# A change to a kernel

A Trainium2 kernel in Tile for eight cores. Each change is traced through the code before it is run; then its result is given, and at the end why.

## The inputs

From the reference program:

~~~python
kernel_name = 'mk_seq_postln_d1_jaxref_r8_e8b795'
~~~

The reference program's inputs, by name, type and shape, before any split over the cores:

~~~text
L0_attn_x: bfloat16 [4, 1024, 128]
L0_attn_Wqa: bfloat16 [128, 64]
L0_attn_Wqb: bfloat16 [64, 128]
L0_attn_Wkva: bfloat16 [128, 32]
L0_attn_Wkvb: bfloat16 [32, 64]
L0_attn_Wout: bfloat16 [128, 128]
L0_attn_bout: bfloat16 [128]
L0_ffn_Wqkv: bfloat16 [6, 128, 3072]
L0_ffn_q_scale: bfloat16 [6, 64]
L0_ffn_k_scale: bfloat16 [6, 64]
L0_ffn_Wo: bfloat16 [6, 1024, 128]
L0_ffn_ln_g: bfloat16 [6, 128]
L0_ffn_ln_b: bfloat16 [6, 128]
L0_ffn_W1: bfloat16 [6, 128, 682]
L0_ffn_b1: bfloat16 [6, 682]
L0_ffn_W2: bfloat16 [6, 341, 128]
L0_ffn_b2: bfloat16 [6, 128]
~~~

## The kernel

This version passes the check below.

~~~python
import numpy as np
import ml_dtypes
import concourse.bass as bass
from concourse import mybir
bf = mybir.dt.bfloat16
f32 = mybir.dt.float32
AF = mybir.ActivationFunctionType
ALU = mybir.AluOpType
AX = mybir.AxisListType
PSUM = bass.MemoryType.PSUM
NEG = -30000.0
DEPTH = 6
def input_shard_spec():
    return {
        "L0_attn_Wqb": (None, "hbm"),
        "L0_attn_Wkvb": (None, "hbm"),
        "L0_attn_Wout": ("hbm", None),
    }
def _bf(a):
    return np.ascontiguousarray(np.asarray(a, np.float32).astype(ml_dtypes.bfloat16))
def _tables():
    t = {}
    t["ident"] = _bf(np.eye(128))
    t["identf"] = np.eye(128).astype(np.float32)
    cen = np.eye(128) - 1.0 / 128
    t["cen"] = _bf(cen)
    t["cenf"] = cen.astype(np.float32)
    t["mean"] = _bf(np.full((128, 128), 1.0 / 128))
    j = np.arange(32)
    inv = 1.0 / 10000.0 ** (2 * j / 64.0)
    base = (2 * j + 0.4 * 64) / (1.4 * 64)
    def rot(theta, sc=1.0):
        m = np.zeros((128, 128))
        for hp in range(2):
            a = 64 * hp + j
            b = a + 32
            m[a, a] = np.cos(theta) * sc
            m[b, a] = -np.sin(theta) * sc
            m[b, b] = np.cos(theta) * sc
            m[a, b] = np.sin(theta) * sc
        return m
    R = np.zeros((128, 32, 128))
    for p in range(32):
        R[:, p, :] = rot(inv * p)
    t["R"] = _bf(R)
    sel = np.zeros((128, 16, 128))
    for k in range(16):
        sel[2 * k, k, :64] = 1
        sel[2 * k + 1, k, 64:] = 1
    t["sel"] = _bf(sel)
    t["M"] = _bf(rot(-32.0 * inv, base**2))
    p = np.arange(32)
    b4 = np.tile(base, 4)[:, None]
    t["sqk"] = np.stack([b4 ** (p / 16.0), b4 ** (-p / 16.0)], 1).astype(np.float32)
    jj, ii = np.meshgrid(np.arange(32), np.arange(32), indexing="ij")
    own = np.where(jj <= ii, 0.0, NEG)
    prv = np.where(jj >= ii, 0.0, NEG)
    col = np.concatenate([prv, own, prv, own], 0)
    m = np.concatenate([col, col], 1)
    m0 = m.copy()
    m0[0:32, 0:32] = NEG
    t["mask2"] = _bf(np.stack([m0, m]))
    kk, qq = np.meshgrid(np.arange(128), np.arange(128), indexing="ij")
    t["causal"] = _bf(np.where(kk <= qq, 0.0, NEG))
    hs = np.zeros((128, 2))
    hs[:64, 0] = 1
    hs[64:, 1] = 1
    t["hsel"] = hs.astype(np.float32)
    invf = 1.0 / 10000.0 ** (np.arange(0, 8, 2) / 8.0)
    fr = np.outer(np.arange(1024), invf)
    c = np.zeros((80, 1024))
    s = np.zeros((80, 1024))
    for r in range(80):
        c[r] = np.cos(fr[:, (r % 8) // 2])
        s[r] = np.sin(fr[:, (r % 8) // 2])
    t["ropec"] = _bf(c)
    t["ropes"] = _bf(s)
    fl = np.zeros((4, 128, 2), np.float32)
    fl[1:, :, 0] = 1.0
    fl[0, :, 1] = NEG
    o = {"flag": fl, "R": t["R"], "sel": t["sel"]}
    o["rope"] = _bf(np.concatenate([c, s], 1))
    o["tb"] = np.ascontiguousarray(np.concatenate([t["ident"], t["causal"], t["cen"], t["M"], t["mask2"][1], t["mean"][:, :1], _bf(hs)], 1))
    o["tf"] = np.ascontiguousarray(
        np.concatenate([t["identf"], t["cenf"], t["sqk"].reshape(128, 64), t["hsel"]], 1).astype(np.float32)
    )
    return o
def kernel(tc, ins, outs):
    nc = tc.nc
    T = {k: nc.inline_tensor(v, name="tab_" + k) for k, v in _tables().items()}
    pid = nc.partition_id()
    seg = pid % 4
    quad = (pid // 4) * 2
    prev = (pid + 7) % 8
    X = ins["L0_attn_x"]
    out = outs[0]
    from contextlib import ExitStack
    with ExitStack() as st:
        cp = st.enter_context(tc.tile_pool(name="const", bufs=1))
        wp = st.enter_context(tc.tile_pool(name="work", bufs=2))
        sp = st.enter_context(tc.tile_pool(name="state", bufs=1))
        lp_ = st.enter_context(tc.tile_pool(name="layer", bufs=2))
        stage1 = ExitStack()
        pbig = stage1.enter_context(tc.tile_pool(name="pbig", bufs=3, space=PSUM))
        psml = stage1.enter_context(tc.tile_pool(name="psml", bufs=2, space=PSUM))
        pstr = []
        def bank(u, shape, dt=f32):
            if not pstr:
                return small(shape, dt)
            return pstr[u].tile(list(shape), dt, tag=f"ps{u}", name=f"ps{u}")
        def big(shape=(128, 1024), dt=f32):
            return pbig.tile(list(shape), dt, tag="big", name="big")
        def small(shape, dt=f32):
            return psml.tile(list(shape), dt, tag="small", name="small")
        def ctile(name, shape, dt=bf, src=None, eng=None):
            t = cp.tile(list(shape), dt, name=name)
            if src is not None:
                (eng or nc.sync).dma_start(out=t[:], in_=src)
            return t
        xB = wp.tile([128, 8, 128], bf, tag="VY", name="xB")
        nc.sync.dma_start(out=xB[:], in_=X[bass.ds(pid // 2, 1)].rearrange("o (c p) d -> p (o c) d", p=128))
        xg = wp.tile([128, 4, 128], bf, tag="PT2", name="xg", bufs=3)
        for j in range(2):
            nc.scalar.dma_start(
                out=xg[:, 2 * j : 2 * j + 2, :],
                in_=X.rearrange("b (g i p) d -> (b g) p i d", i=2, p=128)[bass.ds(pid + 8 * j, 1)].rearrange("o p i d -> p (o i) d"),
            )
        TBW = 128 * 4 + 64 + 1 + 2
        tb = ctile("tb", (128, TBW), src=T["tb"][:, :], eng=nc.scalar)
        ident, causal, cen, M = (tb[:, 128 * i : 128 * i + 128] for i in range(4))
        mask, meanc, hselb = tb[:, 512:576], tb[:, 576:577], tb[:, 577:579]
        WA = cp.tile([128, 96], bf, name="WA")
        nc.sync.dma_start(out=WA[:, 0:64], in_=ins["L0_attn_Wqa"][:, :])
        nc.scalar.dma_start(out=WA[:, 64:96], in_=ins["L0_attn_Wkva"][:, :])
        WB = cp.tile([96, 64], bf, name="WB")
        nc.sync.dma_start(out=WB[0:64, :], in_=ins["L0_attn_Wqb"][:, :])
        nc.scalar.dma_start(out=WB[64:96, 0:32], in_=ins["L0_attn_Wkvb"][:, :])
        rope = wp.tile([80, 2, 1024], bf, tag="aT", name="rope")
        nc.sync.dma_start(out=rope[:], in_=T["rope"].rearrange("p (a b) -> p a b", a=2))
        ropec, ropes = rope[:, 0, :], rope[:, 1, :]
        Wout = ctile("Wout", (64, 128), src=ins["L0_attn_Wout"][:, :], eng=nc.scalar)
        flag = cp.tile([128, 2], f32, name="flag")
        nc.sync.dma_start(out=flag[:], in_=T["flag"][bass.ds(seg, 1)].rearrange("o p f -> (o p) f"))
        prow = cp.tile([31, 128], bf, name="prow")
        nc.gpsimd.dma_start(out=prow[0:6, :], in_=ins["L0_ffn_ln_g"][:, :])
        nc.gpsimd.dma_start(out=prow[6:12, :], in_=ins["L0_ffn_ln_b"][:, :])
        nc.gpsimd.dma_start(out=prow[12:18, :], in_=ins["L0_ffn_b2"][:, :])
        for i, nm in ((18, "L0_ffn_q_scale"), (24, "L0_ffn_k_scale")):
            nc.gpsimd.dma_start(out=prow[i : i + 6, 0:64], in_=ins[nm][:, :])
            nc.gpsimd.dma_start(out=prow[i : i + 6, 64:128], in_=ins[nm][:, :])
        nc.gpsimd.dma_start(out=prow[30:31, :], in_=ins["L0_attn_bout"][:].unsqueeze(0))
        qsb = cp.tile([128, 12, 64], bf, name="qsb")
        nc.gpsimd.dma_start(out=qsb[:, 0:6, :], in_=ins["L0_ffn_q_scale"][:, :].unsqueeze(0).to_broadcast([128, 6, 64]))
        nc.gpsimd.dma_start(out=qsb[:, 6:12, :], in_=ins["L0_ffn_k_scale"][:, :].unsqueeze(0).to_broadcast([128, 6, 64]))
        tf = cp.tile([128, 322], f32, name="tf")
        identf, cenf, hsel = tf[:, 0:128], tf[:, 128:256], tf[:, 320:322]
        sqk = tf[:, 256:320].rearrange("p (a i) -> p a i", a=2)
        sel = cp.tile([128, 16, 128], bf, name="sel")
        mask0 = cp.tile([128, 64], bf, name="mask0")
        nc.vector.tensor_copy(mask0[:], mask)
        nc.vector.tensor_scalar(mask0[0:32, 0:32], mask[0:32, 0:32], flag[0:32, 1:2], None, ALU.add)
        Wl, Wol, W1l, W1g, W2l = {}, {}, {}, {}, {}
        b1r = cp.tile([6, DEPTH, 128], bf, name="b1r")
        nc.gpsimd.memset(b1r[:], 0.0)
        R = ctile("R", (128, 32, 128))
        def load_layer(l):
            w = lp_.tile([128, 3072], bf, tag="Wqkv", name="Wqkv")
            wo = lp_.tile([128, 8, 128], bf, tag="Wo", name="Wo")
            w1 = lp_.tile([128, 6, 128], bf, tag="W1", name="W1")
            w2 = lp_.tile([128, 3, 128], bf, tag="W2", name="W2")
            Wl[l], Wol[l], W1l[l], W2l[l] = w, wo, w1, w2
            W1g[l] = lp_.tile([128, 6, 128], bf, tag="W1g", name="W1g")
            wv = w1[:].rearrange("p (h i) c -> p h (i c)", h=2)
            nc.gpsimd.memset(wv[:, :, 341:384], 0.0)
            nc.gpsimd.memset(w2[64:128, 2, :], 0.0)
            nc.sync.dma_start(out=w[:], in_=ins["L0_ffn_Wqkv"][l])
            nc.sync.dma_start(out=wv[:, :, 0:341], in_=ins["L0_ffn_W1"][l].rearrange("p (h c) -> p h c", h=2))
            nc.sync.dma_start(out=wo[:], in_=ins["L0_ffn_Wo"][l].rearrange("(t p) d -> p t d", p=128))
            W2 = ins["L0_ffn_W2"][l]
            nc.sync.dma_start(out=w2[:, 0:2, :], in_=W2[0:256].rearrange("(i p) d -> p i d", p=128))
            nc.sync.dma_start(out=w2[0:85, 2, :], in_=W2[256:341])
        def late_loads():
            nc.gpsimd.dma_start(out=tf[:], in_=T["tf"][:, :])
            b1 = ins["L0_ffn_b1"]
            for hf in range(2):
                o = 341 * hf
                nc.gpsimd.dma_start(out=b1r[3 * hf : 3 * hf + 2, :, :], in_=b1[:, o : o + 256].rearrange("l (i c) -> i l c", i=2))
                nc.gpsimd.dma_start(out=b1r[3 * hf + 2 : 3 * hf + 3, :, 0:85], in_=b1[:, o + 256 : o + 341].unsqueeze(0))
            nc.gpsimd.dma_start(out=sel[:], in_=T["sel"][:, :, :])
            load_layer(0)
            nc.sync.dma_start(out=R[:], in_=T["R"][:, :, :])
            load_layer(1)
        early = [sp.tile([128, 4096], bf, name=f"recy{i}") for i in range(2)]
        recy = [t[:].rearrange("p (r a f) -> p r a f", r=8, a=4) for t in early]
        rech = [[sp.tile([128, 8, 48], bf, name=f"rech{j}_{k}") for k in range(2)] for j in range(2)]
        reck = [[sp.tile([128, 8, 256], bf, name=f"reck{j}_{k}") for k in range(2)] for j in range(2)]
        recp = [[sp.tile([128, 8, 16], bf, name=f"recp{j}_{k}") for k in range(2)] for j in range(2)]
        recf = [t[:, 1024 * k : 1024 * k + 1024].rearrange("p (r f) -> p r f", r=8) for t in early for k in range(2)]
        allrec = early + [r for g in (rech, reck, recp) for h in g for r in h]
        cc = st.enter_context(
            tc.collective(replica_groups=[list(range(8))], shared_outs=[r[:] for r in allrec], sems=42)
        )
        free_sems = list(cc.sems)
        def bcast(rec, src):
            sem = free_sems.pop()
            pat = "R p a f -> S p R a f" if len(rec.shape) == 4 else "R p f -> S p R f"
            cc.remote_dma_broadcast_einops(rec[:], src, remote_sem=sem, repeat=pat)
            cc.wait_inc(sem, 16, acquire=[rec[:]])
        WQ = cp.tile([96, 80], bf, name="WQ")
        WR = cp.tile([96, 80], bf, name="WR")
        nc.vector.memset(WQ[:], 0.0)
        nc.vector.memset(WR[:], 0.0)
        nc.vector.tensor_copy(WQ[0:64, 0:64], WB[0:64, :])
        wk = WB[64:96, 0:32].rearrange("p (g d v) -> p g d v", g=2, v=2)
        nc.vector.tensor_copy(WQ[64:96, 64:80].rearrange("p (g d) -> p g d", g=2), wk[:, :, :, 0])
        WV = cp.tile([96, 16], bf, name="WV")
        nc.vector.tensor_copy(WV[64:96, :].rearrange("p (g d) -> p g d", g=2), wk[:, :, :, 1])
        wq2 = WQ[:].rearrange("p (i two) -> p i two", two=2)
        wr2 = WR[:].rearrange("p (i two) -> p i two", two=2)
        nc.vector.tensor_scalar(wr2[:, :, 0], wq2[:, :, 1], -1.0, None, ALU.mult)
        nc.vector.tensor_copy(wr2[:, :, 1], wq2[:, :, 0])
        xT = cp.tile([128, 8, 128], bf, name="xT")
        xp = big((128, 8, 128), bf)
        for c in range(8):
            nc.tensor.transpose(xp[:, c, :], xB[:, c, :], ident)
        nc.vector.tensor_copy(xT[:], xp[:])
        xsegT = cp.tile([128, 4, 128], bf, name="xsegT")
        xgp = small((128, 4, 128), bf)
        for c in range(4):
            nc.tensor.transpose(xgp[:, c, :], xg[:, c, :], ident)
        nc.vector.tensor_copy(xsegT[:], xgp[:])
        xTf = xT[:].rearrange("p a b -> p (a b)")
        ap_ = big((96, 1024))
        for i in range(2):
            nc.tensor.matmul(ap_[:, 512 * i : 512 * i + 512], WA[:], xTf[:, 512 * i : 512 * i + 512], start=True, stop=True)
        AT = wp.tile([96, 1024], bf, tag="VY", name="AT")
        nc.scalar.activation(AT[:], ap_[:], AF.Copy)
        qkp = big((80, 1024))
        qkr = big((80, 1024))
        for i in range(2):
            nc.tensor.matmul(qkp[:, 512 * i : 512 * i + 512], WQ[:], AT[:, 512 * i : 512 * i + 512], start=True, stop=True)
            nc.tensor.matmul(qkr[:, 512 * i : 512 * i + 512], WR[:], AT[:, 512 * i : 512 * i + 512], start=True, stop=True)
        t1 = wp.tile([80, 1024], bf, tag="V", name="t1")
        t2 = wp.tile([80, 1024], bf, tag="VY", name="t2")
        qk = wp.tile([80, 1024], bf, tag="aT", name="qk")
        nc.vector.tensor_tensor(t1[:], qkp[:], ropec, ALU.mult)
        nc.vector.tensor_tensor(t2[:], qkr[:], ropes, ALU.mult)
        nc.vector.tensor_tensor(qk[:], t1[:], t2[:], ALU.add)
        KZ = wp.tile([64, 4, 1024], bf, tag="QK1", name="KZ")
        nc.gpsimd.memset(KZ[:], 0.0)
        for g in range(2):
            for a in range(4):
                r = 32 * g + 8 * a
                (nc.sync if a % 2 else nc.scalar).dma_start(out=KZ[r : r + 8, a, :], in_=qk[64 + 8 * g : 72 + 8 * g, :])
        Vx = cp.tile([128, 8, 2, 9], bf, name="Vx")
        nc.vector.memset(Vx[:], 1.0)
        vps = small((128, 8, 16))
        for c in range(8):
            nc.tensor.matmul(vps[:, c, :], AT[64:96, 128 * c : 128 * c + 128], WV[64:96, :], start=True, stop=True)
        nc.vector.tensor_copy(Vx[:, :, :, 0:8], vps[:].rearrange("p c (g d) -> p c g d", g=2))
        late_loads()
        ppsum = small((128, 31), bf)
        nc.tensor.transpose(ppsum[:], prow[:], ident[0:31, 0:31])
        pc = cp.tile([128, 31], f32, name="pc")
        nc.vector.tensor_copy(pc[:], ppsum[:])
        pcb = cp.tile([128, 31], bf, name="pcb")
        nc.vector.tensor_copy(pcb[:], ppsum[:])
        def clampsmall(t, n):
            m = wp.tile([128, 768], f32, tag="sq", name="clm", bufs=1)
            nc.vector.tensor_tensor(m[:, :n], t, t, ALU.mult)
            nc.vector.tensor_scalar(m[:, :n], m[:, :n], 1e-30, 1e-15, ALU.is_lt, ALU.mult)
            nc.vector.tensor_tensor(t, t, m[:, :n], ALU.add)
        clampsmall(pc[:, 18:30], 12)
        clampsmall(qsb[:].rearrange("p a b -> p (a b)"), 768)
        nw = cp.tile([128, 12], f32, name="nw")
        nc.vector.tensor_tensor(nw[:], pc[:, 18:30], pc[:, 18:30], ALU.mult)
        nc.vector.reciprocal(nw[:], nw[:])
        nsel = cp.tile([128, 12, 2], bf, name="nsel")
        for hp in range(2):
            nc.vector.tensor_scalar(nsel[:, :, hp], nw[:], hsel[:, hp : hp + 1], None, ALU.mult)
        mhalf = cp.tile([128, 128], f32, name="mhalf")
        nc.gpsimd.memset(mhalf[:], -0.5)
        ones = cp.tile([128, 64], bf, name="ones")
        nc.gpsimd.memset(ones[:], 1.0)
        bias = cp.tile([128, DEPTH, 6], f32, name="bias")
        rbT = [cp.tile([128, 256], bf, name=f"rbT{j}") for j in range(2)]
        liT = [cp.tile([128, 128], bf, name=f"liT{j}") for j in range(2)]
        for t in rbT + liT:
            nc.gpsimd.memset(t[:], 0.0)
        def prep_layer(l):
            W = Wl[l]
            for i, o in ((l, 0), (6 + l, 1024)):
                v = W[:, o : o + 1024].rearrange("p (h d) -> p h d", d=64)
                nc.gpsimd.tensor_tensor(v, v, qsb[:, i, :].unsqueeze(1).to_broadcast([128, 16, 64]), ALU.mult)
            bp = bank(0, (128, 6))
            nc.tensor.matmul(bp[:], b1r[:, l, :], ident[0:6, 0:6], start=True, stop=False, skip_group_check=True)
            for i in range(6):
                nc.tensor.matmul(
                    bp[:, i : i + 1], W1l[l][:, i, :], pcb[:, 6 + l : 7 + l], start=False, stop=True, skip_group_check=True
                )
            nc.vector.tensor_copy(bias[:, l, :], bp[:])
            nc.gpsimd.tensor_scalar(
                W1g[l][:].rearrange("p a b -> p (a b)"), W1l[l][:].rearrange("p a b -> p (a b)"), pc[:, l : l + 1], None, ALU.mult
            )
        linv1 = sp.tile([128, 8, 8], f32, name="linv1")
        ymsg = [sp.tile([128, 4, 128], bf, name=f"ymsg{i}") for i in range(2)]
        for s in (1, 0):
            for hf in range(4):
                c = 2 * hf + s
                O = small((128, 8, 9))
                for kc in range(c + 1):
                    S = big((128, 2, 4, 128))
                    diag = kc == c
                    if diag:
                        for g in range(2):
                            nc.tensor.matmul(
                                S[:, g], ident, causal.unsqueeze(1).to_broadcast([128, 4, 128]),
                                start=True, stop=False, skip_group_check=True,
                            )
                    for a in range(4):
                        for g in range(2):
                            nc.tensor.matmul(
                                S[:, g, a, :], KZ[32 * g : 32 * g + 32, a, 128 * kc : 128 * kc + 128],
                                qk[32 * g : 32 * g + 32, 128 * c : 128 * c + 128],
                                start=not diag, stop=True, skip_group_check=True,
                            )
                    PT = wp.tile([128, 8, 128], bf, tag="PT2", name="PT1", bufs=3)
                    nc.scalar.activation(
                        PT[:].rearrange("p a b -> p (a b)"), S[:].rearrange("p g a b -> p (g a b)"), AF.Exp, scale=8.0**-0.5
                    )
                    for h in range(8):
                        nc.tensor.matmul(
                            O[:, h, :], PT[:, h, :], Vx[:, kc, h // 4, :],
                            start=(kc == 0 and h == 0), stop=(kc == c), skip_group_check=True,
                        )
                nc.vector.reciprocal(linv1[:, c, :], O[:, :, 8])
                at = wp.tile([128, 64], bf, tag="at1", name="at1")
                nc.vector.tensor_tensor(
                    at[:].rearrange("p (h d) -> p h d", d=8), O[:, :, 0:8],
                    linv1[:, c, :].unsqueeze(2).to_broadcast([128, 8, 8]), ALU.mult,
                )
                atp = small((64, 128), bf)
                nc.tensor.transpose(atp[:], at[:], ident)
                ats = wp.tile([64, 128], bf, tag="ats1", name="ats1")
                nc.vector.tensor_copy(ats[:], atp[:])
                yp = small((128, 128))
                nc.tensor.matmul(yp[:], Wout[:], ats[:], start=True, stop=True)
                nc.vector.tensor_copy(ymsg[s][:, hf, :], yp[:])
            bcast(recy[s], ymsg[s][:])
            if s == 1:
                prep_layer(0)
        stage1.close()
        for u in range(2):
            pstr.append(st.enter_context(tc.tile_pool(name=f"pstr{u}", bufs=4, space=PSUM)))
        def layernorm(u, out_ap, xc, m):
            n = 128 * m
            sq = wp.tile([128, 256], bf, tag="fsq", name="fsq")
            nc.scalar.activation(sq[:, :n], xc[:], AF.Square)
            xcs = wp.tile([128, 256], f32, tag="xcs", name="xcs")
            nc.scalar.activation(xcs[:, :n], xc[:], AF.Copy)
            yield 0.5
            vp = bank(u, (128, m))
            for i in range(m):
                nc.tensor.matmul(vp[:, i : i + 1], sq[:, 128 * i : 128 * i + 128], meanc, start=True, stop=True)
            yield 0.25
            v = wp.tile([128, 2], f32, tag="rv", name="rv")
            nc.vector.tensor_scalar(v[:, :m], vp[:], 1e-5, None, ALU.add)
            yield 0.25
            r = wp.tile([128, 2], f32, tag="rr", name="rr")
            nc.gpsimd.tensor_tensor(r[:, :m], v[:, :m], mhalf[:, 0:m], ALU.pow)
            yield 0.9
            rB = bank(u, (128, n))
            for i in range(m):
                nc.tensor.transpose(rB[:, 128 * i : 128 * i + 128], r[:, i : i + 1].to_broadcast([128, 128]), identf)
            yield 0.45
            nc.vector.tensor_tensor(out_ap, xcs[:, :n], rB[:], ALU.mult)
            yield 0.5
        x1 = [sp.tile([128, 256], f32, name=f"x1_{u}") for u in range(2)]
        def first_ln(j, i):
            y = wp.tile([128, 128], f32, tag="y1", name="y1")
            a, b = (
                recy[i][:, bass.ds(quad + 4 * j + k, 1), bass.ds(seg, 1), :].rearrange("p a b f -> p (a b f)") for k in range(2)
            )
            nc.vector.tensor_tensor(y[:], a, b, ALU.add)
            z = wp.tile([128, 128], f32, tag="z1", name="z1")
            nc.vector.scalar_tensor_tensor(z[:], y[:], pc[:, 30:31], xsegT[:, 2 * j + i, :], ALU.add, ALU.add)
            yield 0.6
            zc = bank(j, (128, 128))
            nc.tensor.matmul(zc[:], cenf, z[:], start=True, stop=True)
            yield 0.6
            yield from layernorm(j, x1[j][:, 128 * i : 128 * i + 128], zc, 1)
        def make_xs(xs, f):
            f(xs[64:128, 1:257], slice(64, 128))
            f(xs[0:64, 0:256], slice(0, 64))
        xs_cur = {}
        xs2 = {}
        xcur = list(x1)
        xms = {}
        I32 = mybir.dt.int32
        def nosync(ins, prev):
            tc.add_manual_dep(
                ins.ins, prev.ins.name,
                mybir.DependencyInfo(mybir.DependencyClass.NoSync, mybir.DependencyReason.DATA), reason="table order",
            )
        def layer_input(l, u, f):
            xs = wp.tile([128, 257], bf, tag=f"xsa{u}", name=f"xsa{u}", bufs=2)
            make_xs(xs, f)
            xs_cur[u] = xs
            nc.gpsimd.memset(xs[0:64, 256:257], 0.0)
            bcast(rech[u][l % 2], xs[:, 209:257])
        linv2 = sp.tile([128, DEPTH * 4, 16], bf, name="linv2")
        def rsqrt_norm(n2, n, w, rb):
            def tl(nm, dt):
                return wp.tile([n, w], dt, tag=nm, name=nm)
            x = tl("nv", f32)[:]
            nc.vector.tensor_scalar(x, n2, 1e-24, None, ALU.max)
            yield 0.28
            it = tl("it", I32)[:]
            nc.vector.tensor_scalar(it, x.bitcast(I32), 1, -1, ALU.logical_shift_right, ALU.bitwise_xor)
            yield 0.24
            iy = tl("iy", I32)[:]
            nc.vector.tensor_scalar(iy, it, 1.0, float(0x5F3759E0), ALU.mult, ALU.add)
            y = iy.bitcast(f32)
            hh, tt = tl("nh", f32)[:], tl("nt", f32)[:]
            yield 0.24
            nc.vector.tensor_tensor(hh, y, y, ALU.mult)
            yield 0.28
            nc.vector.tensor_tensor(hh, hh, x, ALU.mult)
            yield 0.28
            nc.vector.tensor_scalar(tt, hh, 0.375, -1.25, ALU.mult, ALU.add)
            yield 0.24
            nc.vector.tensor_tensor(tt, tt, hh, ALU.mult)
            yield 0.28
            nc.vector.scalar_tensor_tensor(rb[:], tt, 1.875, y, ALU.add, ALU.mult)
            yield 0.3
        P = {}
        def proj(l, u):
            W, xs = Wl[l], xs_cur[u]
            qk1 = wp.tile([128, 2, 8, 256], bf, tag="QK1", name="QK1")
            sq = wp.tile([128, 2, 8, 256], bf, tag="sq", name="sq", bufs=1)
            V = wp.tile([128, 2, 1024], bf, tag="V", name="V")
            VY = wp.tile([128, 2, 1024], bf, tag="VY", name="VY")
            P["V", u], P["VY", u] = V, VY
            rbs = {}
            def qk_mm(c, k):
                ps = bank(u, (128, 4, 128))
                for t in range(4):
                    o = 1024 * (1 - k // 2) + 128 * (4 * (k % 2) + t)
                    nc.tensor.matmul(ps[:, t, :], W[:, o : o + 128], xs[:, 128 * c : 128 * c + 128], start=True, stop=True)
                return ps
            def qk_evac(c, k, ps):
                v = (slice(None), 1 - k // 2, slice(4 * (k % 2), 4 * (k % 2) + 4), slice(128 * c, 128 * c + 128))
                nc.scalar.activation(qk1[v], ps[:], AF.Copy)
                (nc.vector if k % 2 else nc.gpsimd).tensor_tensor(sq[v], qk1[v], qk1[v], ALU.mult)
            def v_mm(c, i):
                vp = bank(u, (128, 512))
                nc.tensor.matmul(
                    vp[:], xs[:, 128 * c : 128 * c + 128], W[:, 2048 + 512 * i : 2560 + 512 * i], start=True, stop=True
                )
                return vp
            def v_evac(c, i, vp):
                nc.scalar.activation(V[:, c, 512 * i : 512 * i + 512], vp[:], AF.Copy)
            def norms(c):
                n2 = bank(u, (128, 2, 16))
                for a in (1, 0):
                    for t in range(8):
                        nc.tensor.matmul(
                            n2[:, a, 2 * t : 2 * t + 2], sq[:, a, t, 128 * c : 128 * c + 128], nsel[:, 6 * a + l, :],
                            start=True, stop=True,
                        )
                return n2
            def heads_first(c):
                tp = bank(u, (32, 128), bf)
                nc.tensor.transpose(tp[:], rbs[c][:], ident)
                yield 0.35
                nc.vector.tensor_copy(rbT[u][0:32, 128 * c : 128 * c + 128], tp[:])
                yield 0.25
            def scale(c, a):
                for th in range(2):
                    rp = bank(u, (128, 4, 128))
                    for t in range(4):
                        nc.tensor.matmul(
                            rp[:, t, :], sel[:, 8 * a + 4 * th + t, :], rbT[u][:, 128 * c : 128 * c + 128],
                            start=True, stop=True, skip_group_check=True,
                        )
                    yield 0.5
                    v = qk1[:, a, 4 * th : 4 * th + 4, 128 * c : 128 * c + 128]
                    nc.vector.tensor_tensor(v, v, rp[:], ALU.mult)
            jobs = [(qk_mm, qk_evac, 1, k) for k in range(4)] + [(v_mm, v_evac, 1, k) for k in range(2)]
            jobs += [(qk_mm, qk_evac, 0, k) for k in range(4)] + [(v_mm, v_evac, 0, k) for k in range(2)]
            newton = {}
            def step(c):
                if c in newton:
                    return next(newton[c], None)
            last = None
            hx = wp.tile([128, 48], bf, tag="hx", name="hx")
            for n, (mm, ev, c, k) in enumerate(jobs):
                if n == 5:
                    nc.gpsimd.tensor_copy(hx[:], rech[u][l % 2][:, bass.ds(prev, 1), :].rearrange("p a f -> p (a f)"))
                    nc.gpsimd.tensor_scalar(xs[64:128, 0:1], hx[64:128, 47:48], flag[64:128, 0:1], None, ALU.mult)
                ps = mm(c, k)
                if n == 7:
                    n2 = norms(1)
                    rbs[1] = wp.tile([128, 32], bf, tag="rb", name="rb")
                    newton[1] = rsqrt_norm(n2[:].rearrange("p a h -> p (a h)"), 128, 32, rbs[1])
                yield 0.25
                if n >= 8:
                    step(1)
                if last:
                    last[0](*last[1:])
                yield 0.25
                if n >= 8:
                    step(1)
                last = (ev, c, k, ps)
            last[0](*last[1:])
            nc.sync.dma_start(out=VY[32:128, :, :], in_=V[0:96, :, :])
            nc.sync.dma_start(out=VY[0:32, 1, :], in_=V[96:128, 0, :])
            for d in newton[1]:
                yield d
            n2 = norms(0)
            yield 0.5
            rbs[0] = wp.tile([128, 32], bf, tag="rb", name="rb")
            newton[0] = rsqrt_norm(n2[:].rearrange("p a h -> p (a h)"), 128, 32, rbs[0])
            yield from heads_first(1)
            for a in (1, 0):
                for d in scale(1, a):
                    step(0)
                    yield 0.3
                    step(0)
                    yield 0.3
            for d in newton[0]:
                yield d
            yield from heads_first(0)
            for a in (1, 0):
                yield from scale(0, a)
            for i in range(2):
                vh = bank(u, (32, 512))
                nc.tensor.matmul(vh[:], hx[:, 15:47], W[:, 2048 + 512 * i : 2560 + 512 * i], start=True, stop=True)
                yield 0.35
                nc.scalar.activation(VY[0:32, 0, 512 * i : 512 * i + 512], vh[:], AF.Copy)
            KK = wp.tile([128, 64, 64], bf, tag="KK", name="KK")
            P["KK", u] = KK
            Q = wp.tile([128, 64, 32], bf, tag="Q", name="Q")
            P["Q", u] = Q
            src = qk1[:].rearrange("p a t (b i) -> p (a t b) i", i=32)
            KB = KK[:].rearrange("p (t b) i -> p t b i", b=8)
            kx = wp.tile([128, 8, 32], bf, tag="kx", name="kx")
            def rot_mm(g):
                ps = bank(u, (128, 4, 128))
                for i in range(4):
                    nc.tensor.matmul(ps[:, i, :], R[:, 4 * g + i, :], src[:, :, 4 * g + i], start=True, stop=True, skip_group_check=True)
                return ps
            def rot_evac(g, ps, a):
                dst = KK[:, :, 32 + 4 * g : 36 + 4 * g] if a else Q[:, :, 4 * g : 4 * g + 4]
                nc.vector.tensor_tensor(
                    dst, ps[:, :, 64 * a : 64 * a + 64].rearrange("p i m -> p m i"),
                    sqk[:, a, 4 * g : 4 * g + 4].unsqueeze(1).to_broadcast([128, 64, 4]), ALU.mult,
                )
            def m_mm(g):
                ps = bank(u, (128, 8, 8, 8))
                nc.tensor.matmul(
                    ps[:].rearrange("p t b i -> p (t b) i"), M, KK[:, :, 32 + 8 * g : 40 + 8 * g], start=True, stop=True
                )
                return ps
            def m_evac(g, ps):
                nc.scalar.activation(KB[:, :, 1:8, 8 * g : 8 * g + 8], ps[:, :, 0:7, :], AF.Copy)
                nc.scalar.activation(kx[:, :, 8 * g : 8 * g + 8], ps[:, :, 7, :], AF.Copy)
            pss = {0: rot_mm(0)}
            mps = {}
            for g in range(8):
                yield 0.3
                rot_evac(g, pss[g], 1)
                if g + 1 < 8:
                    pss[g + 1] = rot_mm(g + 1)
                if g % 2 == 0 and g:
                    mps[g // 2 - 1] = m_mm(g // 2 - 1)
                yield 0.35
                rot_evac(g, pss[g], 0)
                if g % 2 == 0 and g:
                    m_evac(g // 2 - 1, mps[g // 2 - 1])
            mps[3] = m_mm(3)
            yield 0.4
            m_evac(3, mps[3])
            bcast(reck[u][l % 2], kx[:].rearrange("p t i -> p (t i)"))
        def attn(l, u):
            x = xcur[u]
            Q, KK = P["Q", u], P["KK", u]
            aT = wp.tile([128, 8, 256], bf, tag="aT", name="aT")
            xs = wp.tile([128, 257], bf, tag=f"xsf{u}", name=f"xsf{u}", bufs=2)
            xm = wp.tile([128, 256], f32, tag=f"xm{u}", name="xm")
            xs2[u], xms[u] = xs, xm
            nc.gpsimd.memset(xs[0:64, 256:257], 0.0)
            for c in (1, 0):
                if c == 0:
                    nc.vector.tensor_copy(
                        KK[:].rearrange("p (t b) i -> p t b i", b=8)[:, :, 0, 0:32],
                        reck[u][l % 2][:, bass.ds(prev, 1), :].rearrange("p a (t i) -> p (a t) i", i=32),
                    )
                    yield 0.3
                mk = mask if c else mask0[:]
                PT = wp.tile([128, 2, 8, 2, 32], bf, tag="PT2", name="PT2", bufs=3)
                def s_mm(hp):
                    S = bank(u, (128, 8, 2, 32))
                    nc.tensor.matmul(
                        S[:].rearrange("p t r i -> p t (r i)"), ident, mk.unsqueeze(1).to_broadcast([128, 8, 64]),
                        start=True, stop=False, skip_group_check=True,
                    )
                    pr = slice(64 * hp, 64 * hp + 64)
                    for t in range(8):
                        for b in range(4):
                            rt, r = b // 2, b % 2
                            m = 8 * t + 4 * c + b
                            nc.tensor.matmul(
                                S[64 * rt : 64 * rt + 64, t, r, :], KK[pr, m, :], Q[pr, m, :],
                                start=False, stop=True, skip_group_check=True, tile_position=(64 * hp, 64 * rt),
                            )
                        if t % 4 == 3:
                            yield 0.5
                    nc.scalar.activation(
                        PT[:, hp].rearrange("p b c d -> p (b c d)"), S[:].rearrange("p b c d -> p (b c d)"), AF.Exp, scale=8.0
                    )
                yield from s_mm(0)
                yield from s_mm(1)
                yield 0.7
                V, VY = P["V", u][:, c, :], P["VY", u][:, c, :]
                lp = bank(u, (128, 2, 4, 2))
                for hp in range(2):
                    for tq in range(4):
                        nc.tensor.matmul(
                            lp[:, :, tq, hp], PT[:, hp, 2 * tq : 2 * tq + 2].rearrange("p t r i -> p (t r i)"),
                            hselb, start=True, stop=True, skip_group_check=True,
                        )
                yield 0.25
                li = linv2[:, 4 * l + 2 * u + c, :]
                with nc.allow_low_precision(reason="softmax denominators feed a bf16 product"):
                    nc.vector.reciprocal(li, lp[:].rearrange("p a b c -> p (a b c)"))
                for rt in range(2):
                    O = bank(u, (128, 8, 2, 32))
                    rows = slice(64 * rt, 64 * rt + 64)
                    for t in range(8):
                        for r in range(2):
                            for hp in range(2):
                                vt = V if r else VY
                                h = 2 * t + hp
                                nc.tensor.matmul(
                                    O[64 * hp : 64 * hp + 64, t, r, :], vt[rows, 64 * h : 64 * h + 64], PT[rows, hp, t, r, :],
                                    start=True, stop=True, skip_group_check=True, tile_position=(64 * rt, 64 * hp),
                                )
                        if rt == 0 and t == 3:
                            tp = bank(u, (16, 128), bf)
                            nc.tensor.transpose(tp[:], li, ident)
                            yield 0.3
                            nc.vector.tensor_copy(liT[u][0:16, :], tp[:])
                            yield 0.2
                        elif t % 4 == 3:
                            yield 0.5
                    lb = bank(u, (128, 4, 128))
                    for tq in range(4):
                        nc.tensor.matmul(lb[:, tq, :], sel[:, 4 * rt + tq, :], liT[u][:], start=True, stop=True, skip_group_check=True)
                    lbs = wp.tile([128, 512], bf, tag="nb", name="lbs")
                    yield 0.3
                    nc.scalar.activation(lbs[:], lb[:].rearrange("p q f -> p (q f)"), AF.Copy)
                    nc.vector.tensor_tensor(
                        aT[:, :, 128 * c + 64 * rt : 128 * c + 64 * rt + 64], O[:].rearrange("p t r i -> p t (r i)"),
                        lbs[:].rearrange("p (t f) -> p t f", f=64), ALU.mult,
                    )
                yield 1.1
                cs = slice(128 * c, 128 * c + 128)
                yp = bank(u, (128, 128))
                for t in range(8):
                    nc.tensor.matmul(yp[:], Wol[l][:, t, :], aT[:, t, cs], start=(t == 0), stop=(t == 7))
                yield 0.7
                nc.vector.tensor_tensor(xs[64:128, 128 * c + 1 : 128 * c + 129], yp[64:128], x[64:128, cs], ALU.add)
                nc.vector.tensor_tensor(xs[0:64, cs], yp[0:64], x[0:64, cs], ALU.add)
                if c:
                    bcast(recp[u][l % 2], xs[:, 241:257])
                nc.vector.tensor_tensor(xm[:, cs], yp[:], x[:, cs], ALU.add)
        def ffn(l, u):
            xm, xs = xms[u], xs2[u]
            hsrc = recp[u][l % 2][64:128, bass.ds(prev, 1), 15:16].rearrange("p a f -> p (a f)")
            nc.gpsimd.tensor_scalar(xs[64:128, 0:1], hsrc, flag[64:128, 0:1], None, ALU.mult)
            yield 0.5
            xc = bank(u, (128, 256))
            nc.tensor.matmul(xc[:], cen, xs[:, 0:256], start=True, stop=True)
            yield 0.4
            xn = wp.tile([128, 256], bf, tag="xn", name="xn")
            yield from layernorm(u, xn[:], xc, 2)
            gl = wp.tile([128, 3, 256], bf, tag="gl", name="gl")
            hT = wp.tile([128, 3, 256], bf, tag="hT", name="hT")
            hgs = {}
            for k in range(3):
                ps = bank(u, (128, 2, 256))
                for j, (g, i) in enumerate([((1, 0), (1, 1)), ((1, 2), (0, 0)), ((0, 1), (0, 2))][k]):
                    hgs[g, i] = ps[:, j, :]
                    nc.tensor.matmul(ps[:, j, :], W1g[l][:, 3 * g + i, :], xn[:], start=True, stop=True, skip_group_check=True)
                yield 0.25
            for i in range(3):
                nc.scalar.activation(gl[:, i, :], hgs[1, i], AF.Gelu, bias=bias[:, l, 3 + i : 4 + i])
                yield 0.3
            for i in range(3):
                nc.vector.scalar_tensor_tensor(hT[:, i, :], hgs[0, i], bias[:, l, i : i + 1], gl[:, i, :], ALU.add, ALU.mult)
                yield 0.15
            yield 0.3
            fp = bank(u, (128, 256))
            for i in range(3):
                nc.tensor.matmul(fp[:], W2l[l][:, i, :], hT[:, i, :], start=(i == 0), stop=(i == 2))
            yield 0.6
            b2 = pc[:, 12 + l : 13 + l]
            if l + 1 < DEPTH:
                layer_input(
                    l + 1, u, lambda o, p: nc.vector.scalar_tensor_tensor(o, fp[p], b2[p], xm[p], ALU.add, ALU.add)
                )
            xo = wp.tile([128, 256], f32, tag=f"xo{u}", name="xo")
            nc.vector.scalar_tensor_tensor(xo[:], fp[:], b2, xm[:], ALU.add, ALU.add)
            xcur[u] = xo
            yield 0.8
            if l + 1 == DEPTH:
                for c in range(2):
                    final(u, 2 * u + c, xo[:, 128 * c : 128 * c + 128], x1[u][:, 128 * c : 128 * c + 128])
        def final(u, s, x, x0):
            z = wp.tile([128, 128], f32, tag="z1", name="z1")
            nc.vector.tensor_tensor(z[:], x, x0, ALU.add)
            zc = bank(u, (128, 128))
            nc.tensor.matmul(zc[:], z[:], cenf, start=True, stop=True)
            v = wp.tile([128, 1], f32, tag="fv", name="fv")
            sq = wp.tile([128, 256], bf, tag="fsq", name="fsq")
            nc.scalar.activation(sq[:, 0:128], zc[:], AF.Square, accum_out=v[:])
            v2 = wp.tile([128, 1], f32, tag="fv2", name="fv2")
            nc.vector.tensor_scalar(v2[:], v[:], 1.0 / 128, 1e-5, ALU.mult, ALU.add)
            r = wp.tile([128, 1], f32, tag="fr", name="fr")
            nc.gpsimd.tensor_tensor(r[:], v2[:], mhalf[:, 0:1], ALU.pow)
            ob = wp.tile([128, 128], bf, tag="ob", name="ob")
            nc.vector.tensor_scalar(ob[:], zc[:], r[:, 0:1], None, ALU.mult)
            bcast(recf[s], ob[:])
            o4 = out.rearrange("(s q) (g i p) d -> s i p (q g) d", s=2, i=2, p=128)
            nc.sync.dma_start(out=o4[s // 2, s % 2], in_=recf[s][:])
        def stream(u):
            yield OFFSET * u
            for i in (1, 0):
                yield from first_ln(u, i)
            layer_input(0, u, lambda o, p: nc.gpsimd.tensor_copy(o, x1[u][p]))
            yield 0.8
            for l in range(DEPTH):
                if u and 0 < l < DEPTH - 1:
                    load_layer(l + 1)
                yield from proj(l, u)
                yield from attn(l, u)
                if u == 0 and l + 1 < DEPTH:
                    prep_layer(l + 1)
                yield from ffn(l, u)
        OFFSET = 10.0
        ET = mybir.EngineType
        with tc.manual_schedule(engines={ET.PE, ET.Pool}):
            streams = [stream(0), stream(1)]
            now = [0.0, 0.0]
            live = [0, 1]
            while live:
                u = min(live, key=lambda k: (now[k], k))
                d = next(streams[u], None)
                if d is None:
                    live.remove(u)
                else:
                    now[u] += d
        for u in range(2):
            print("stream", u, now[u])
~~~

## The check

Each version is built for the chip and then run in the instruction-level simulator with its race detector on. The run must end, and the outputs must be finite and agree with the reference within bounds. A version can fail by a data race, a semaphore race, a deadlock, NaN or inf, wrong values, a read of memory that it has not written, or a refusal by the build. The simulator fills memory that was never written with NaN and refuses most reads of bytes that still belong to an earlier tile. Tile gives a tile its slot at its first write; tiles of one tag take their slots in the order in which the code first writes them, while other ready work may be reordered; a deadlock over slots is found when the kernel is built.

## Change 1, to the kernel above

~~~diff
--- before.py
+++ after.py
@@ -748,7 +748,7 @@
                 if u == 0 and l + 1 < DEPTH:
                     prep_layer(l + 1)
                 yield from ffn(l, u)
-        OFFSET = 10.0
+        OFFSET = 1.5
         ET = mybir.EngineType
         with tc.manual_schedule(engines={ET.PE, ET.Pool}):
             streams = [stream(0), stream(1)]
~~~

### Trace

1. The diff has one hunk: `OFFSET = 10.0` becomes `OFFSET = 1.5`. `stream(u)` reads it in `yield OFFSET * u`, so it sets only how far stream 1 lags stream 0 in emission. No shape, bank, semaphore or index is edited. What moves is the order of instructions inside `tc.manual_schedule(engines={ET.PE, ET.Pool})`, so the PE and Pool orders change, as does the order of first writes in some of the tags both streams share: `PT2`, `fsq` and others.

2. Start times. One `first_ln` yields 0.6 + 0.6, then layernorm's 0.5 + 0.25 + 0.25 + 0.9 + 0.45 + 0.5, which is 4.05. Two of them give 8.1, and 0.8 follows `layer_input`. Stream 0 enters `proj(0, 0)` at 8.9. Stream 1 formerly entered at 18.9 and now enters at 10.4. Both streams yield the same amounts, so the lag stays 1.5 in every layer.

3. Weights: does `load_layer(l + 1)` or `prep_layer(l + 1)` now come in the wrong order? Stream 1 calls the load at its start of layer l, 1.5 after stream 0 started that layer. All layer l-1 uses by stream 0 and by stream 1 are already emitted, so the two `layer` slots can turn over. Stream 0's `prep_layer(l + 1)` comes after its `attn(l)`, many units later than 1.5, so `Wl[l + 1]` exists; layers 0 and 1 come from `late_loads`. This place is sound.

4. Semaphores: each `bcast` pops its own semaphore from 42. The count is 2 for recy, then per stream 6 rech + 6 reck + 6 recp = 36, and 4 recf, 42 in all. The interleave does not alter it.

5. Tags with two slots: `QK1`, `V`, `VY`, `KK` and `Q` hold one tile per stream in flight. A lag of 1.5 leaves one each, and the next layer's tile comes after that stream's own earlier use. PSUM is separate per stream through `pstr[u]`, four banks each. Nothing stands out here.

6. The tag `sq` has one slot: `sq = wp.tile([128, 2, 8, 256], bf, tag="sq", name="sq", bufs=1)`. How long does stream 0 hold it? The first write is in `qk_evac`, and the last reads are the matmuls of `norms(0)`. The twelve jobs take two 0.25 yields each, so the loop ends 6.0 after entry. The newton generator has eight yields and gets eight `step(1)` calls in jobs 8 to 11, so little remains. `norms(0)` is emitted about 6.0 after entry, at about 14.9. With a lag of 10, stream 1 did not touch `sq` until after that.

7. With a lag of 1.5, times after stream 0's entry are these. Job n has its matmuls at 0.5n, and its evacuation comes at 0.5(n+1) + 0.25. Stream 0's Pool squares (`k` even) fall at 0.75 (job 0), 1.75 (job 2), 3.75 (job 6, c=0 k=0) and 4.75 (job 8). Stream 1's job 0 evacuation falls at 1.5 + 0.75 = 2.25, and with k=0 its square is `nc.gpsimd.tensor_tensor(sq[v], ...)`. The Pool order therefore is: stream 0 jobs 0 and 2, stream 1 job 0, and later stream 0 jobs 6 and 8.

8. Can stream 1's square get the slot? The sole slot belongs to stream 0's tile until all its accessors finish, including `norms(0)`, which reads `sq[:, a, t, 0:128]`. Those columns for k=0 and k=2 are written by Pool jobs 6 and 8 of stream 0. Both stand behind stream 1's job 0 square in the fixed Pool order, and the Trainium skill gives GpSimd's queue as strict FIFO. So the stream 1 square waits for the release, the release waits for `norms(0)`, `norms(0)` waits for stream 0's job 6 square, and that waits behind the stream 1 square. The cycle closes.

9. Could reordering open it? Pool is named in `manual_schedule`, so its order stays as emitted. Vector may delay the odd-k squares, but that does not move job 6 on Pool. Stream 1's tile cannot precede stream 0's, since first writes of a tag follow code order.

10. Weighing: the `sq` cycle arises in layer 0 on every schedule and needs no data. It is a slot cycle, found while the kernel is built, before any race or value could show. The forecast is a deadlock.

Verdict before the run: it deadlocks (chance of passing: 4 in 100).

### Result

The version deadlocked.

~~~text
concourse.bass_interp.DeadlockException: Deadlock detected!
Tile Wqkv_2629 (needed by I-2636, InstDMACopy from kernel.py::176) is waiting for a slot of tag 'Wqkv' (without tag= or offset=, a tile's tag is its name) of pool 'layer' (bufs=2); all of that tag's slots are held by Wqkv_248, Wqkv_261.
Tile Wo_2630 (needed by I-2638, InstDMACopy from kernel.py::178) is waiting for a slot of tag 'Wo' (without tag= or offset=, a tile's tag is its name) of pool 'layer' (bufs=2); all of that tag's slots are held by Wo_249, Wo_262.
Tile W2_2632 (needed by I-2639, InstDMACopy from kernel.py::180) is waiting for a slot of tag 'W2' (without tag= or offset=, a tile's tag is its name) of pool 'layer' (bufs=2); all of that tag's slots are held by W2_251, W2_264.
Tile sq_1239 (needed by I-1276, InstTensorTensor from kernel.py::454) is waiting for a slot of tag 'sq' (without tag= or offset=, a tile's tag is its name) of pool 'work' (bufs=1); all of that tag's slots are held by sq_1208.
If the tiles on a line above must be live at the same time, raise bufs= for their tag or give some of them another tag.
Core 0, ins I-1271, InstTensorCopy from kernel.py::499 deadlocked waiting for instruction I-1263, InstTensorTensor from kernel.py::454 to start in instruction I-1271
Core 0, ins I-1272, InstTensorScalarPtr from kernel.py::500 deadlocked waiting for instruction I-1271, InstTensorCopy from kernel.py::499 to complete in instruction I-1272
Core 0, ins I-1284, InstMatmult from kernel.py::449 deadlocked waiting for instruction I-1272, InstTensorScalarPtr from kernel.py::500 to complete in instruction I-1284
Core 0, ins I-1285, InstMatmult from kernel.py::449 deadlocked waiting for instruction I-1272, InstTensorScalarPtr from kernel.py::500 to complete in instruction I-1285
Core 0, ins I-1285, InstMatmult from kernel.py::449 deadlocked waiting for instruction I-1284, InstMatmult from kernel.py::449 to start in instruction I-1285
[cut]
~~~

## Trying a fix

Steps 7 and 8 found it: `sq_1239`, needed by I-1276 at line 454, waits on `sq_1208` in the one-slot tag. A repair must end each hold before the other stream's Pool square blocks it. Tiles per chunk `c` with two slots keep the tag's 8192 bytes.

~~~diff
--- before.py
+++ after.py
@@ -267,5 +267,5 @@
         nc.vector.tensor_copy(pcb[:], ppsum[:])
         def clampsmall(t, n):
-            m = wp.tile([128, 768], f32, tag="sq", name="clm", bufs=1)
+            m = wp.tile([128, 768], f32, tag="sq", name="clm", bufs=2)
             nc.vector.tensor_tensor(m[:, :n], t, t, ALU.mult)
             nc.vector.tensor_scalar(m[:, :n], m[:, :n], 1e-30, 1e-15, ALU.is_lt, ALU.mult)
@@ -438,5 +438,5 @@
             W, xs = Wl[l], xs_cur[u]
             qk1 = wp.tile([128, 2, 8, 256], bf, tag="QK1", name="QK1")
-            sq = wp.tile([128, 2, 8, 256], bf, tag="sq", name="sq", bufs=1)
+            sq = {c: wp.tile([128, 2, 8, 128], bf, tag="sq", name="sq", bufs=2) for c in (1, 0)}
             V = wp.tile([128, 2, 1024], bf, tag="V", name="V")
             VY = wp.tile([128, 2, 1024], bf, tag="VY", name="VY")
@@ -452,5 +452,5 @@
                 v = (slice(None), 1 - k // 2, slice(4 * (k % 2), 4 * (k % 2) + 4), slice(128 * c, 128 * c + 128))
                 nc.scalar.activation(qk1[v], ps[:], AF.Copy)
-                (nc.vector if k % 2 else nc.gpsimd).tensor_tensor(sq[v], qk1[v], qk1[v], ALU.mult)
+                (nc.vector if k % 2 else nc.gpsimd).tensor_tensor(sq[c][v[:3] + (slice(None),)], qk1[v], qk1[v], ALU.mult)
             def v_mm(c, i):
                 vp = bank(u, (128, 512))
@@ -466,5 +466,5 @@
                     for t in range(8):
                         nc.tensor.matmul(
-                            n2[:, a, 2 * t : 2 * t + 2], sq[:, a, t, 128 * c : 128 * c + 128], nsel[:, 6 * a + l, :],
+                            n2[:, a, 2 * t : 2 * t + 2], sq[c][:, a, t, :], nsel[:, 6 * a + l, :],
                             start=True, stop=True,
                         )
~~~

From stream 0's entry, its tiles live 0.75 to 3.5 and 3.75 to 6.0, stream 1's 2.25 to 5.0 and 5.25 to 7.5. Each first write finds the tile two back fully emitted, so no cycle remains. Space is unchanged, since 4096 bytes also hold `clm`'s 3072. The other shared tags keep one live tile per stream at this lag. The main risk is a hidden fault from the new interleaving, such as a race between cores. Chance of passing: 85 in 100.

The patched version passed the check.

The run confirms that the slot cycle is gone with `OFFSET = 1.5` kept; the patched version was not run on a chip. It cures the fault and gives up none of the change. "A repair must end each hold" is false: at 2.25 stream 0's tile is still held, until 3.5, and stream 1's square takes the second slot. Full tiles with `bufs=2` are another place, untested, at 8192 bytes more per partition.

## Why change 1 failed

The deciding rule is a single slot under a fixed order: nothing that the release of the slot's present tile needs may stand, on an engine whose order is fixed, behind an instruction that waits for that release. Here the waiting instruction is stream 1's first square on Pool. It comes from the code's `bufs=1` and `tc.manual_schedule`, and the message bears it out. Before the change, 10.0 put stream 1's first square at 10.75, after `norms(0)` of stream 0 at 6.0.

On a chip. The build stops while the instructions are being ordered, so no program exists and nothing reaches a chip.

The trace in hindsight. Step 8 decided it; steps 6 and 7 supplied its times, and 0.75, 1.75, 2.25, 3.75, 4.75 and 6.0 all recount. Step 7's evacuation formula misses only job 11, which is evacuated at 6.0 and not 6.25, and nothing rests on that.

Step 8 closed the cycle through stream 0's job 6 square, which does stand behind stream 1's square on Pool. The message prints an earlier link that the trace left out: stream 0's `hx` copy at 2.5, then the write of `xs[64:128, 0:1]`, which the c=0 projection matmuls need. PE, whose order is fixed too, holds a further link that the trace left out: stream 1's `norms(1)` at 5.0 reads the tile that waits for the slot, and it stands before stream 0's `norms(0)` at 6.0.

The `layer` waits do not contradict step 3: they likely follow from the stall, and they did not return in the patched version, which leaves those tags alone. The semaphore count of step 4, 2 + 36 + 4 = 42, stands.

To carry over. When a change shifts two interleaved streams under a fixed engine order, find each tag with one slot and check, on every engine whose order is fixed, that no work which the first stream's tile still needs for its release is emitted behind an instruction of the second stream that waits for the slot, its first write or anything that depends on it.
